# Ordering of the Vector engine's multiply and low-part split work within a slot of the hand-synchronised DLRM tower

A Trainium2 kernel in raw Bass, reviewed for correctness before it was run.

## The reference

~~~python
import numpy as np
import jax
import jax.numpy as jnp
def _softmax(x, axis=-1):
    return jax.nn.softmax(x, axis=axis)
def _gelu(x):
    return jax.nn.gelu(x, approximate=True)
def _silu(x):
    return jax.nn.silu(x)
def _sigmoid(x):
    return jax.nn.sigmoid(x)
def _layernorm(x, axis=-1, eps=1e-05):
    m = jnp.mean(x, axis=axis, keepdims=True)
    v = jnp.var(x, axis=axis, keepdims=True)
    return (x - m) / jnp.sqrt(v + eps)
def _scatter_add(tgt, idx, src, axis=0):
    return tgt.at[idx].add(src)
def _segment_sum(src, seg, n):
    return jax.ops.segment_sum(src, seg, n)
kernel_name = 'mk_dlrm_tower_d1_rec_r8_01dc1e'
def setup_inputs(seed: int=0):
    np.random.seed(seed)
    _w = jnp.asarray
    def _rec_inputs():
        import jax
        import jax.numpy as jnp
        _tk = jax.random.key(seed)
        dense_ctx = jax.random.normal(jax.random.fold_in(_tk, 190), (1024, 16), jnp.float32)
        ids = jnp.stack([jax.random.randint(jax.random.fold_in(_tk, 200 + f), (1024,), 0, v, jnp.int32) for f, v in enumerate([125000, 1250, 1000, 125000, 125000, 1250, 12500, 1250, 1000, 1000, 1250, 125000, 1250, 12500, 1250, 1250, 1000, 1000, 12500, 125000, 125000, 1250, 125000, 125000, 12500, 125000, 125000, 125000, 12500, 125000, 12500, 1000])], axis=1)
        tbl_0 = 0.05 * jax.random.normal(jax.random.fold_in(_tk, 500 + 0), (125000, 16), jnp.float32)
        tbl_1 = 0.05 * jax.random.normal(jax.random.fold_in(_tk, 500 + 1), (1250, 16), jnp.float32)
        tbl_2 = 0.05 * jax.random.normal(jax.random.fold_in(_tk, 500 + 2), (1000, 16), jnp.float32)
        tbl_3 = 0.05 * jax.random.normal(jax.random.fold_in(_tk, 500 + 3), (125000, 16), jnp.float32)
        tbl_4 = 0.05 * jax.random.normal(jax.random.fold_in(_tk, 500 + 4), (125000, 16), jnp.float32)
        tbl_5 = 0.05 * jax.random.normal(jax.random.fold_in(_tk, 500 + 5), (1250, 16), jnp.float32)
        tbl_6 = 0.05 * jax.random.normal(jax.random.fold_in(_tk, 500 + 6), (12500, 16), jnp.float32)
        tbl_7 = 0.05 * jax.random.normal(jax.random.fold_in(_tk, 500 + 7), (1250, 16), jnp.float32)
        tbl_8 = 0.05 * jax.random.normal(jax.random.fold_in(_tk, 500 + 8), (1000, 16), jnp.float32)
        tbl_9 = 0.05 * jax.random.normal(jax.random.fold_in(_tk, 500 + 9), (1000, 16), jnp.float32)
        tbl_10 = 0.05 * jax.random.normal(jax.random.fold_in(_tk, 500 + 10), (1250, 16), jnp.float32)
        tbl_11 = 0.05 * jax.random.normal(jax.random.fold_in(_tk, 500 + 11), (125000, 16), jnp.float32)
        tbl_12 = 0.05 * jax.random.normal(jax.random.fold_in(_tk, 500 + 12), (1250, 16), jnp.float32)
        tbl_13 = 0.05 * jax.random.normal(jax.random.fold_in(_tk, 500 + 13), (12500, 16), jnp.float32)
        tbl_14 = 0.05 * jax.random.normal(jax.random.fold_in(_tk, 500 + 14), (1250, 16), jnp.float32)
        tbl_15 = 0.05 * jax.random.normal(jax.random.fold_in(_tk, 500 + 15), (1250, 16), jnp.float32)
        tbl_16 = 0.05 * jax.random.normal(jax.random.fold_in(_tk, 500 + 16), (1000, 16), jnp.float32)
        tbl_17 = 0.05 * jax.random.normal(jax.random.fold_in(_tk, 500 + 17), (1000, 16), jnp.float32)
        tbl_18 = 0.05 * jax.random.normal(jax.random.fold_in(_tk, 500 + 18), (12500, 16), jnp.float32)
        tbl_19 = 0.05 * jax.random.normal(jax.random.fold_in(_tk, 500 + 19), (125000, 16), jnp.float32)
        tbl_20 = 0.05 * jax.random.normal(jax.random.fold_in(_tk, 500 + 20), (125000, 16), jnp.float32)
        tbl_21 = 0.05 * jax.random.normal(jax.random.fold_in(_tk, 500 + 21), (1250, 16), jnp.float32)
        tbl_22 = 0.05 * jax.random.normal(jax.random.fold_in(_tk, 500 + 22), (125000, 16), jnp.float32)
        tbl_23 = 0.05 * jax.random.normal(jax.random.fold_in(_tk, 500 + 23), (125000, 16), jnp.float32)
        tbl_24 = 0.05 * jax.random.normal(jax.random.fold_in(_tk, 500 + 24), (12500, 16), jnp.float32)
        tbl_25 = 0.05 * jax.random.normal(jax.random.fold_in(_tk, 500 + 25), (125000, 16), jnp.float32)
        tbl_26 = 0.05 * jax.random.normal(jax.random.fold_in(_tk, 500 + 26), (125000, 16), jnp.float32)
        tbl_27 = 0.05 * jax.random.normal(jax.random.fold_in(_tk, 500 + 27), (125000, 16), jnp.float32)
        tbl_28 = 0.05 * jax.random.normal(jax.random.fold_in(_tk, 500 + 28), (12500, 16), jnp.float32)
        tbl_29 = 0.05 * jax.random.normal(jax.random.fold_in(_tk, 500 + 29), (125000, 16), jnp.float32)
        tbl_30 = 0.05 * jax.random.normal(jax.random.fold_in(_tk, 500 + 30), (12500, 16), jnp.float32)
        tbl_31 = 0.05 * jax.random.normal(jax.random.fold_in(_tk, 500 + 31), (1000, 16), jnp.float32)
        _rk = jax.random.fold_in(_tk, 7)
        W_top1 = 0.0606339 * jax.random.normal(jax.random.fold_in(_tk, 801), (272, 512), jnp.float32)
        W_top2 = 0.0441942 * jax.random.normal(jax.random.fold_in(_tk, 802), (512, 256), jnp.float32)
        W_top3 = 0.0625 * jax.random.normal(jax.random.fold_in(_tk, 803), (256, 1), jnp.float32)
        b_top1 = jnp.zeros((512,), jnp.float32)
        b_top2 = jnp.zeros((256,), jnp.float32)
        return (dense_ctx, ids, tbl_0, tbl_1, tbl_2, tbl_3, tbl_4, tbl_5, tbl_6, tbl_7, tbl_8, tbl_9, tbl_10, tbl_11, tbl_12, tbl_13, tbl_14, tbl_15, tbl_16, tbl_17, tbl_18, tbl_19, tbl_20, tbl_21, tbl_22, tbl_23, tbl_24, tbl_25, tbl_26, tbl_27, tbl_28, tbl_29, tbl_30, tbl_31, W_top1, b_top1, W_top2, b_top2, W_top3)
    dense_ctx, ids, tbl_0, tbl_1, tbl_2, tbl_3, tbl_4, tbl_5, tbl_6, tbl_7, tbl_8, tbl_9, tbl_10, tbl_11, tbl_12, tbl_13, tbl_14, tbl_15, tbl_16, tbl_17, tbl_18, tbl_19, tbl_20, tbl_21, tbl_22, tbl_23, tbl_24, tbl_25, tbl_26, tbl_27, tbl_28, tbl_29, tbl_30, tbl_31, W_top1, b_top1, W_top2, b_top2, W_top3 = _rec_inputs()
    def _L0_rec_setup():
        import jax, jax.numpy as jnp
        import numpy as np
        NUM_FIELDS = 32
        EMBED_DIM = 16
        BATCH = 512
        CROSS_SIZES = [128, 128, 128]
        def _cin_forward(x, Ws, bs):
            x0 = x
            h = x
            xs = []
            n_layers = len(Ws)
            for i in range(n_layers):
                B, F, E = x0.shape
                G = h.shape[1]
                z = (x0[:, :, None, :] * h[:, None, :, :]).reshape(B, F * G, E)
                y = jax.nn.relu(jnp.einsum('oc,bce->boe', Ws[i], z) + bs[i][None, :, None])
                if i != n_layers - 1:
                    half = y.shape[1] // 2
                    x_keep, h = (y[:, :half, :], y[:, half:, :])
                else:
                    x_keep, h = (y, y)
                xs.append(x_keep)
            return jnp.sum(jnp.concatenate(xs, axis=1), axis=2)
        key = jax.random.key(seed)
        ks = jax.random.split(key, 8)
        x = jax.random.normal(ks[0], (BATCH, NUM_FIELDS, EMBED_DIM), dtype=jnp.float32)
        prev = NUM_FIELDS
        inp = {'x': x}
        for i, cs in enumerate(CROSS_SIZES):
            in_ch = NUM_FIELDS * prev
            scale = 1.0 / np.sqrt(in_ch)
            inp[f'W{i}'] = jax.random.uniform(ks[1 + 2 * i], (cs, in_ch), dtype=jnp.float32, minval=-scale, maxval=scale)
            inp[f'b{i}'] = jax.random.uniform(ks[2 + 2 * i], (cs,), dtype=jnp.float32, minval=-scale, maxval=scale)
            prev = cs // 2
        return inp
    _L0_rec_all = _L0_rec_setup()
    _L0_rec_in = {k: v for k, v in _L0_rec_all.items() if k in ('W0', 'b0', 'W1', 'b1', 'W2', 'b2')}
    del _L0_rec_all
    return {'dense_ctx': dense_ctx, 'ids': ids, 'tbl_0': tbl_0, 'tbl_1': tbl_1, 'tbl_2': tbl_2, 'tbl_3': tbl_3, 'tbl_4': tbl_4, 'tbl_5': tbl_5, 'tbl_6': tbl_6, 'tbl_7': tbl_7, 'tbl_8': tbl_8, 'tbl_9': tbl_9, 'tbl_10': tbl_10, 'tbl_11': tbl_11, 'tbl_12': tbl_12, 'tbl_13': tbl_13, 'tbl_14': tbl_14, 'tbl_15': tbl_15, 'tbl_16': tbl_16, 'tbl_17': tbl_17, 'tbl_18': tbl_18, 'tbl_19': tbl_19, 'tbl_20': tbl_20, 'tbl_21': tbl_21, 'tbl_22': tbl_22, 'tbl_23': tbl_23, 'tbl_24': tbl_24, 'tbl_25': tbl_25, 'tbl_26': tbl_26, 'tbl_27': tbl_27, 'tbl_28': tbl_28, 'tbl_29': tbl_29, 'tbl_30': tbl_30, 'tbl_31': tbl_31, 'W_top1': W_top1, 'b_top1': b_top1, 'W_top2': W_top2, 'b_top2': b_top2, 'W_top3': W_top3, 'L0_rec_W0': _L0_rec_in['W0'], 'L0_rec_b0': _L0_rec_in['b0'], 'L0_rec_W1': _L0_rec_in['W1'], 'L0_rec_b1': _L0_rec_in['b1'], 'L0_rec_W2': _L0_rec_in['W2'], 'L0_rec_b2': _L0_rec_in['b2']}
def reference(dense_ctx, ids, tbl_0, tbl_1, tbl_2, tbl_3, tbl_4, tbl_5, tbl_6, tbl_7, tbl_8, tbl_9, tbl_10, tbl_11, tbl_12, tbl_13, tbl_14, tbl_15, tbl_16, tbl_17, tbl_18, tbl_19, tbl_20, tbl_21, tbl_22, tbl_23, tbl_24, tbl_25, tbl_26, tbl_27, tbl_28, tbl_29, tbl_30, tbl_31, W_top1, b_top1, W_top2, b_top2, W_top3, L0_rec_W0, L0_rec_b0, L0_rec_W1, L0_rec_b1, L0_rec_W2, L0_rec_b2):
    import jax
    import jax.numpy as jnp
    def _L0_rec_ref(x, W0, b0, W1, b1, W2, b2):
        import jax, jax.numpy as jnp
        import numpy as np
        NUM_FIELDS = 32
        EMBED_DIM = 16
        BATCH = 512
        CROSS_SIZES = [128, 128, 128]
        def _cin_forward(x, Ws, bs):
            x0 = x
            h = x
            xs = []
            n_layers = len(Ws)
            for i in range(n_layers):
                B, F, E = x0.shape
                G = h.shape[1]
                z = (x0[:, :, None, :] * h[:, None, :, :]).reshape(B, F * G, E)
                y = jax.nn.relu(jnp.einsum('oc,bce->boe', Ws[i], z) + bs[i][None, :, None])
                if i != n_layers - 1:
                    half = y.shape[1] // 2
                    x_keep, h = (y[:, :half, :], y[:, half:, :])
                else:
                    x_keep, h = (y, y)
                xs.append(x_keep)
            return jnp.sum(jnp.concatenate(xs, axis=1), axis=2)
        return _cin_forward(x, [W0, W1, W2], [b0, b1, b2])
    e = jnp.stack([tbl_0[ids[:, 0]], tbl_1[ids[:, 1]], tbl_2[ids[:, 2]], tbl_3[ids[:, 3]], tbl_4[ids[:, 4]], tbl_5[ids[:, 5]], tbl_6[ids[:, 6]], tbl_7[ids[:, 7]], tbl_8[ids[:, 8]], tbl_9[ids[:, 9]], tbl_10[ids[:, 10]], tbl_11[ids[:, 11]], tbl_12[ids[:, 12]], tbl_13[ids[:, 13]], tbl_14[ids[:, 14]], tbl_15[ids[:, 15]], tbl_16[ids[:, 16]], tbl_17[ids[:, 17]], tbl_18[ids[:, 18]], tbl_19[ids[:, 19]], tbl_20[ids[:, 20]], tbl_21[ids[:, 21]], tbl_22[ids[:, 22]], tbl_23[ids[:, 23]], tbl_24[ids[:, 24]], tbl_25[ids[:, 25]], tbl_26[ids[:, 26]], tbl_27[ids[:, 27]], tbl_28[ids[:, 28]], tbl_29[ids[:, 29]], tbl_30[ids[:, 30]], tbl_31[ids[:, 31]]], axis=1)
    z = _L0_rec_ref(e, L0_rec_W0, L0_rec_b0, L0_rec_W1, L0_rec_b1, L0_rec_W2, L0_rec_b2)
    z = z.reshape(z.shape[0], -1)
    h = jnp.concatenate([z, dense_ctx], axis=1)
    h = jnp.maximum(h @ W_top1 + b_top1, 0.0)
    h = jnp.maximum(h @ W_top2 + b_top2, 0.0)
    y = h @ W_top3
    return y
_drawn_inputs = setup_inputs
def setup_inputs(seed=0):
    import zlib
    import numpy as np
    out = dict(_drawn_inputs(seed))
    spreads = {'b_top1': (0.0, 0.356), 'b_top2': (0.0, 0.402)}
    factors = {'tbl_0': 8.0,
     'tbl_1': 8.0,
     'tbl_2': 8.0,
     'tbl_3': 8.0,
     'tbl_4': 8.0,
     'tbl_5': 8.0,
     'tbl_6': 8.0,
     'tbl_7': 8.0,
     'tbl_8': 8.0,
     'tbl_9': 8.0,
     'tbl_10': 8.0,
     'tbl_11': 8.0,
     'tbl_12': 8.0,
     'tbl_13': 8.0,
     'tbl_14': 8.0,
     'tbl_15': 8.0,
     'tbl_16': 8.0,
     'tbl_17': 8.0,
     'tbl_18': 8.0,
     'tbl_19': 8.0,
     'tbl_20': 8.0,
     'tbl_21': 8.0,
     'tbl_22': 8.0,
     'tbl_23': 8.0,
     'tbl_24': 8.0,
     'tbl_25': 8.0,
     'tbl_26': 8.0,
     'tbl_27': 8.0,
     'tbl_28': 8.0,
     'tbl_29': 8.0,
     'tbl_30': 8.0,
     'tbl_31': 8.0,
     'L0_rec_W0': 8.0,
     'L0_rec_W1': 8.0,
     'L0_rec_W2': 8.0,
     'L0_rec_b0': 4.936,
     'L0_rec_b1': 7.234,
     'L0_rec_b2': 7.274}
    for name, (base, spread) in spreads.items():
        noise = np.random.default_rng([zlib.crc32(name.encode()), seed]).standard_normal(out[name].shape)
        drawn = base * np.exp(spread * noise) if base else spread * noise
        out[name] = jnp.asarray(drawn.astype(out[name].dtype))
    for name, factor in factors.items():
        out[name] = (out[name] * factor).astype(out[name].dtype)
    return out
~~~

## The kernel before

This version deadlocked:

~~~text
DeadlockException: Deadlock detected!
simulate(): machine quiescent with 29 timeline(s) still parked — deadlock:
  core 0 I-1070: parked on DeviceAcquire { device: Engine { engine: PE, component: WAIT_STAGE }, role: OTHER, parts: DeviceParts { mask: 65535, mode: 0 } }
  core 0 I-1070: parked on SemWait { wait: SyncWait { sync_type: semaphore, id: 137, ant_name: Some("s_high2"), wait_mode: sem_ge_imm, wait_value: Some(2), wait_reg: None }, receive_overhead_ns: 29 }
  core 0 I-1071: parked on DeviceAcquire { device: Engine { engine: PE, component: WAIT_STAGE }, role: OTHER, parts: DeviceParts { mask: 65535, mode: 0 } }
  core 0 I-1072: parked on DeviceAcquire { device: Engine { engine: PE, component: WAIT_STAGE }, role: OTHER, parts: DeviceParts { mask: 65535, mode: 0 } }
  core 0 I-1073: parked on DeviceAcquire { device: Engine { engine: PE, component: WAIT_STAGE }, role: OTHER, parts: DeviceParts { mask: 65535, mode: 0 } }
  core 0 I-1075: parked on DeviceAcquire { device: Engine { engine: PE, component: WAIT_STAGE }, role: OTHER, parts: DeviceParts { mask: 65535, mode: 0 } }
  core 0 I-1076: parked on DeviceAcquire { device: Engine { engine: PE, component: WAIT_STAGE }, role: OTHER, parts: DeviceParts { mask: 65535, mode: 0 } }
  core 0 I-1078: parked on DeviceAcquire { device: Engine { engine: PE, component: WAIT_STAGE }, role: OTHER, parts: DeviceParts { mask: 65535, mode: 0 } }
[cut]
~~~

~~~python
from contextlib import ExitStack
import concourse.bass as bass
from concourse import mybir
ALU = mybir.AluOpType
ACT = mybir.ActivationFunctionType
F32 = mybir.dt.float32
F32R = mybir.dt.float32r
I32 = mybir.dt.int32
U32 = mybir.dt.uint32
P = 128
FIELDS = 32
EMBED = 16
HALF = 64
QUAD = 4
COLS = QUAD * P
TILES_PER_BLOCK = EMBED // QUAD
ITEM = 2
GROUP = 4
CHUNKS = FIELDS * HALF // P
GROUPS = CHUNKS // GROUP
ITEMS = CHUNKS // ITEM
XROWS = FIELDS + FIELDS // 2
DENSE = 16
TOP1, TOP2 = 512, 256
def number(t):
    return TILES_PER_BLOCK * t[0] + t[1]
def after(t, n):
    return (t[0], t[1] + n)
def uses_of_parity(t):
    return TILES_PER_BLOCK // 2 * t[0] + t[1] // 2 + 1
TAIL = (0, -1)
SLOT = [(1, 0), (1, 1), (2, 0), (1, 2), (2, 1), (1, 3), TAIL, (0, 0), (2, 2), (1, 4), (0, 1),
        (2, 3), (1, 5), (2, 4), (1, 6), (2, 5), (1, 7), (2, 6), (2, 7)]
START = 2
WHOLE, BY_POOL, BY_DVE = range(3)
SPLIT = (BY_POOL, BY_DVE)
RING = (4, 4, 2)
RAW_RING = (None, 2, 1)
LOOKUPS_AFTER = (0, 1, 2, 1, 1, 2, 1)
def kind_of(item):
    if item[0] == 1:
        return WHOLE
    return BY_DVE if item[0] == 0 or item == (2, 6) else BY_POOL
def slot_items(n, tiles):
    tile = {0: n + 1, 1: n, 2: n - 1}
    return [x for x in SLOT if 0 <= tile[x[0]] < tiles]
def of_kind(items, kind):
    return [x for x in items if x != TAIL and kind_of(x) == kind]
class Plan:
    def __init__(self, tiles):
        self.tiles = tiles
        self.steady = [len(of_kind(SLOT, kind)) for kind in (WHOLE, *SPLIT)]
        assert all(TILES_PER_BLOCK * n % ring == 0 for n, ring in zip(self.steady, RING))
        assert all(TILES_PER_BLOCK * self.steady[kind] % RAW_RING[kind] == 0 for kind in SPLIT)
    def items(self, s):
        return slot_items(number(s), self.tiles) if isinstance(s[0], int) else SLOT
    def before(self, kind, n):
        return sum(len(of_kind(slot_items(m, self.tiles), kind)) for m in range(-1, n))
    def entry(self, s, item):
        kind = kind_of(item)
        rank = of_kind(self.items(s), kind).index(item)
        if isinstance(s[0], int):
            return self.before(kind, number(s)) + rank
        return TILES_PER_BLOCK * self.steady[kind] * s[0] + self.before(kind, s[1]) + rank
    def place(self, s, item, ring):
        kind = kind_of(item)
        if isinstance(s[0], int):
            return self.entry(s, item) % ring[kind]
        return (self.before(kind, s[1]) + of_kind(SLOT, kind).index(item)) % ring[kind]
def dlrm_tower(nc, dense_ctx, ids, tables, w_top1, b_top1, w_top2, b_top2, w_top3,
               w0, b0, w1, b1, w2, b2, xcols, out):
    batch = ids.shape[0]
    BLOCKS = batch // P
    TILES = BLOCKS * TILES_PER_BLOCK
    assert len(tables) == FIELDS
    plan = Plan(TILES)
    LAST0, LAST1, LAST2 = (0, GROUP // ITEM - 1), (1, ITEMS - 1), (2, ITEMS - 1)
    with ExitStack() as ctx:
        def sb(name, shape, dt=F32):
            return ctx.enter_context(nc.sbuf_tensor(name, shape, dt))
        def ps(name, shape):
            return ctx.enter_context(nc.psum_tensor(name, shape, F32))
        def sem(name):
            return ctx.enter_context(nc.semaphore(name))
        w0T_high = sb("w0T_high", [P, GROUP, P], F32R)
        w0T_low = sb("w0T_low", [P, GROUP, P], F32R)
        w0T_tail = sb("w0T_tail", [FIELDS, P])
        w1T = sb("w1T", [P, CHUNKS, P])
        w2T_high = sb("w2T_high", [P, CHUNKS, P], F32R)
        w2T_low = sb("w2T_low", [P, CHUNKS, P], F32R)
        wt3 = sb("wt3", [P, TOP2 // P])
        ident = sb("ident", [P, P])
        bias0 = sb("bias0", [P, 1])
        bias1 = sb("bias1", [P, 1])
        bias_sum = sb("bias_sum", [P, 2])
        neg_bias = sb("neg_bias", [P, 2])
        bias_all = sb("bias_all", [P, 2])
        bt1 = sb("bt1", [P, TOP1 // P])
        bt2 = sb("bt2", [P, TOP2 // P])
        ids_sb = sb("ids_sb", [P, BLOCKS, FIELDS], I32)
        ids_now = sb("ids_now", [P, FIELDS], I32)
        looked_up = sb("looked_up", [P, FIELDS, EMBED])
        emb = sb("emb", [P, FIELDS, EMBED])
        four_times = sb("four_times", [P, QUAD, GROUP, FIELDS])
        xrows = sb("xrows", [XROWS, COLS])
        shifted = sb("shifted", [P, GROUP, COLS])
        shifted_tail = sb("shifted_tail", [FIELDS, COLS])
        spread = [sb(f"spread{p}", [P, CHUNKS, COLS]) for p in range(2)]
        prod = [sb(f"prod{r}", [P, ITEM, COLS]) for r in range(RING[WHOLE])]
        prod_tail = sb("prod_tail", [FIELDS, COLS])
        unsplit = [None] + [[sb(f"unsplit{kind}{r}", [P, ITEM, COLS]) for r in range(RAW_RING[kind])]
                            for kind in SPLIT]
        high = [None] + [[sb(f"high{kind}{r}", [P, ITEM, COLS], F32R) for r in range(RING[kind])]
                         for kind in SPLIT]
        low = [None] + [[sb(f"low{kind}{r}", [P, ITEM, COLS], F32R) for r in range(RING[kind])]
                        for kind in SPLIT]
        acc_kept = sb("acc_kept", [P, COLS])
        acc_last = sb("acc_last", [P, COLS])
        z_kept = sb("z_kept", [P, batch])
        z_last = sb("z_last", [P, batch])
        y0 = ps("y0", [P, COLS])
        y1 = ps("y1", [P, COLS])
        y2 = [ps(f"y2_{p}", [P, COLS]) for p in range(2)]
        h0 = [ps(f"h0_{p}", [P, COLS]) for p in range(2)]
        h1 = ps("h1", [P, COLS])
        xT = ps("xT", [P, COLS])
        prep = [bank[:, :].rearrange("p (a b) -> p a b", b=P) for bank in y2]
        s_ids = sem("s_ids")
        s_w0 = sem("s_w0")
        s_w1 = sem("s_w1")
        s_w2 = sem("s_w2")
        s_dense = sem("s_dense")
        s_biases = sem("s_biases")
        s_top_w = sem("s_top_w")
        s_top_b = sem("s_top_b")
        s_ones = sem("s_ones")
        s_ident = sem("s_ident")
        s_neg = sem("s_neg")
        s_sym = sem("s_sym")
        s_turned = sem("s_turned")
        s_stored = sem("s_stored")
        s_w_high = sem("s_w_high")
        s_denseT = sem("s_denseT")
        s_now = sem("s_now")
        s_block = sem("s_block")
        s_looked = sem("s_looked")
        s_emb = sem("s_emb")
        s_four = sem("s_four")
        s_xT = sem("s_xT")
        s_xrows = sem("s_xrows")
        s_xcols = sem("s_xcols")
        s_shifted = sem("s_shifted")
        s_spread = [[sem(f"s_spread{p}{g}") for g in range(GROUPS)] for p in range(2)]
        s_made = [sem(f"s_made{kind}") for kind in (WHOLE, *SPLIT)]
        s_high = [None] + [sem(f"s_high{kind}") for kind in SPLIT]
        s_low = [None] + [sem(f"s_low{kind}") for kind in SPLIT]
        s_used = [sem(f"s_used{kind}") for kind in (WHOLE, *SPLIT)]
        s_tail = sem("s_tail")
        s_tail_used = sem("s_tail_used")
        s_h0 = sem("s_h0")
        s_h1 = sem("s_h1")
        s_sum0 = sem("s_sum0")
        s_sum1 = sem("s_sum1")
        s_sum2 = sem("s_sum2")
        s_fold = sem("s_fold")
        s_z = sem("s_z")
        s_top = sem("s_top")
        s_relu = sem("s_relu")
        s_row = sem("s_row")
        s_out = sem("s_out")
        flat = lambda ap: ap.rearrange("p a b -> p (a b)")
        w1_raw = flat(spread[0][:, 0:4, :])
        w2_raw = flat(spread[0][:, 4:8, :])
        w0_raw = flat(spread[0][:, 8:10, :])
        w0_wide = flat(spread[0][:, 10:14, :])
        w0_dist = flat(spread[0][:, 14:16, :])
        hidden1 = spread[0][:, 0:8, :]
        wt1 = spread[0][:, 8:10, :]
        wt2 = flat(spread[0][:, 10:12, :]).rearrange("p (c n) -> p c n", n=TOP2)
        wt1_dense = spread[0][0:DENSE, 12, :]
        denseT = flat(spread[0][0:DENSE, 13:15, :])
        dense_raw = spread[0][:, 15, 0:BLOCKS * DENSE]
        hidden2 = spread[1]
        y_rows = [acc_kept, acc_last]
        PREP_GROUPS = 2 + 2 * GROUPS
        block = ctx.enter_context(nc.Block())
        @block.sync
        def _(sp):
            sp.dma_start(ids_sb[:, :, :], ids.rearrange("(n p) f -> p n f", p=P)).then_inc(s_ids, 16)
            sp.dma_start(w0_raw, w0[:, :]).then_inc(s_w0, 16)
            sp.dma_start(w1_raw[0:HALF, :], w1[HALF:P, :]).then_inc(s_w1, 16)
            sp.dma_start(w1_raw[HALF:P, :], w1[0:HALF, :]).then_inc(s_w1, 16)
            sp.dma_start(w2_raw, w2[:, :]).then_inc(s_w2, 16)
            for to, of in ((bias0[HALF:P, :], b0[HALF:P]), (bias1[0:HALF, :], b1[HALF:P]),
                           (bias_all[0:HALF, 0:1], b0[0:HALF]), (bias_all[HALF:P, 0:1], b1[0:HALF]),
                           (bias_all[:, 1:2], b2)):
                sp.dma_start(to, of.rearrange("(p a) -> p a", a=1)).then_inc(s_biases, 16)
            def load_factors(t):
                sp.wait_ge(s_xrows, number(t) + 1)
                sp.dma_start(xcols[number(t)], xrows[:, :]).then_inc(s_xcols, 16)
                sp.wait_ge(s_xcols, 16 * (number(t) + 1))
                x = xcols[number(t)]
                for j in range(GROUP):
                    sp.dma_start(shifted[FIELDS * j:FIELDS * (j + 1), :, :],
                                 bass.AP(x.tensor, x.offset + j * COLS,
                                         [[COLS, FIELDS], [GROUP * COLS, GROUP], [1, COLS]])
                                 ).then_inc(s_shifted, 16)
                sp.dma_start(shifted_tail[:, :], x[FIELDS // 2:XROWS, :]).then_inc(s_shifted, 16)
                k = t[1]
                for g in range(GROUPS):
                    if not (isinstance(t[0], int) and number(t) < 2):
                        item = (2, GROUP // ITEM * (g + 1) - 1)
                        sp.wait_ge(s_made[kind_of(item)], plan.entry(after(t, -1), item) + 1)
                    for half in range(2):
                        sp.dma_start(spread[k % 2][HALF * half:HALF * (half + 1), GROUP * g:GROUP * (g + 1), :],
                                     bass.AP(x.tensor, x.offset + (2 * GROUP * g + half) * COLS,
                                             [[0, HALF], [2 * COLS, GROUP], [1, COLS]])
                                     ).then_inc(s_spread[k % 2][g], 16)
            sp.dma_start(wt3[:, :], w_top3.rearrange("(c p) n -> p (c n)", p=P), allow_slow_non_contiguous=True).then_inc(s_top_b, 16)
            sp.dma_start(bt1[:, :], b_top1.rearrange("(c p) -> p c", p=P), allow_slow_non_contiguous=True).then_inc(s_top_b, 16)
            sp.dma_start(bt2[:, :], b_top2.rearrange("(c p) -> p c", p=P), allow_slow_non_contiguous=True).then_inc(s_top_b, 16)
            sp.wait_ge(s_stored, PREP_GROUPS)
            load_factors((0, 0))
            load_factors((0, 1))
            load_factors((0, 2))
            with sp.Fori(0, BLOCKS - 1) as i:
                for k in range(START, START + TILES_PER_BLOCK):
                    load_factors((i, k + 1))
            load_factors((BLOCKS - 1, START + 1))
            sp.wait_ge(s_made[kind_of(LAST2)], plan.entry((BLOCKS - 1, TILES_PER_BLOCK - 1), LAST2) + 1)
            sp.dma_start(dense_raw.rearrange("p (n c) -> p n c", c=DENSE),
                         dense_ctx.rearrange("(n p) c -> p n c", p=P)).then_inc(s_dense, 16)
            sp.dma_start(wt1, w_top1[0:2 * P, :].rearrange("(c p) n -> p c n", p=P)).then_inc(s_top_w, 16)
            sp.dma_start(wt1_dense, w_top1[2 * P:2 * P + DENSE, :]).then_inc(s_top_w, 16)
            sp.dma_start(wt2, w_top2.rearrange("(c p) n -> p c n", p=P)).then_inc(s_top_w, 16)
            for n in range(2):
                sp.wait_ge(s_row, n + 1)
                sp.dma_start(out.rearrange("b a -> a b")[:, TOP1 * n:TOP1 * (n + 1)],
                             y_rows[n][0:1, :]).then_inc(s_out, 16)
            sp.wait_ge(s_out, 32)
        @block.gpsimd
        def _(pool):
            pool.memset(ident[:, :], 0.0).then_inc(s_ones, 1)
            pool.wait_ge(s_ones, 1)
            pool.affine_select(out=ident[:, :], in_=ident[:, :], compare_op=ALU.not_equal, fill=1.0,
                               base=0, pattern=[[-1, P]], channel_multiplier=1).then_inc(s_ident, 1)
            pool.wait_ge(s_ids, 16)
            def next_ids(b):
                pool.tensor_copy(ids_now[:, :], ids_sb[:, bass.ds(b, 1), :]).then_inc(s_now, 1)
                pool.wait_ge(s_now, b + 1)
                pool.sem_inc(s_block, 1)
            def begin(b):
                pool.wait_ge(s_looked, 16 * FIELDS * b)
                pool.wait_ge(s_emb, b)
                next_ids(b)
            def look_up(f):
                pool.indirect_dma_start(
                    out=looked_up[:, f, :], out_offset=None, in_=tables[f][:, :],
                    in_offset=bass.IndirectOffsetOnAxis(ap=ids_now[:, f:f + 1].bitcast(U32), axis=0),
                ).then_inc(s_looked, 16)
            def split_low(s, item):
                e, kind = plan.entry(s, item), BY_POOL
                pool.wait_ge(s_high[kind], e + 1)
                r = plan.place(s, item, RING)
                pool.tensor_tensor(low[kind][r][:, :, :], unsplit[kind][plan.place(s, item, RAW_RING)][:, :, :],
                                   high[kind][r][:, :, :].bitcast(F32), ALU.subtract).then_inc(s_low[kind], 1)
            def slot(s):
                quarter = (s[1] + 2) % TILES_PER_BLOCK
                b = s[0] + (s[1] + 2) // TILES_PER_BLOCK + 1
                left = list(range(FIELDS // TILES_PER_BLOCK)) if not isinstance(b, int) or b < BLOCKS else []
                mine = of_kind(plan.items(s), BY_POOL)
                for n, item in enumerate(mine):
                    split_low(s, item)
                    if n == 1 and left and quarter == 0:
                        begin(b)
                    if n >= 1:
                        for _ in range(LOOKUPS_AFTER[n]):
                            if left:
                                look_up(FIELDS // TILES_PER_BLOCK * quarter + left.pop(0))
                for f in left:
                    look_up(FIELDS // TILES_PER_BLOCK * quarter + f)
            next_ids(0)
            for f in range(FIELDS):
                look_up(f)
            begin(1)
            for f in range(FIELDS // TILES_PER_BLOCK):
                look_up(f)
            for k in range(-1, START):
                slot((0, k))
            with pool.Fori(0, BLOCKS - 2) as i:
                for k in range(START, START + TILES_PER_BLOCK):
                    slot((i, k))
            for k in range(START, 2 * TILES_PER_BLOCK + 1):
                slot((BLOCKS - 2, k))
        @block.tensor
        def _(pe):
            def turn(n, chunks, rows, source):
                if n >= 2:
                    pe.wait_ge(s_stored, n - 1)
                for c in range(chunks):
                    last = pe.transpose(prep[n % 2][0:rows, c, :], source(c), ident[:, :])
                last.then_inc(s_turned, 1)
            pe.wait_ge(s_ident, 1)
            pe.wait_ge(s_sym, 6)
            turn(0, GROUP, P, lambda c: w0_dist[:, P * c:P * (c + 1)])
            turn(1, 1, FIELDS, lambda c: w0_dist[:, P * GROUP:P * GROUP + FIELDS])
            pe.wait_ge(s_w1, 32)
            for g in range(GROUPS):
                turn(2 + g, GROUP, P, lambda c: w1_raw[:, P * (GROUP * g + c):P * (GROUP * g + c + 1)])
            pe.wait_ge(s_w2, 16)
            for g in range(GROUPS):
                turn(2 + GROUPS + g, GROUP, P, lambda c: w2_raw[:, P * (GROUP * g + c):P * (GROUP * g + c + 1)])
            pe.wait_ge(s_stored, PREP_GROUPS)
            def turn_x(t):
                pe.wait_ge(s_four, number(t) + 1)
                if not (isinstance(t[0], int) and number(t) == 0):
                    pe.wait_ge(s_xrows, number(t))
                    pe.wait_ge(s_made[kind_of(LAST0)], plan.entry(after(t, -2), LAST0) + 1)
                for e in range(QUAD):
                    last = pe.transpose(xT[:, P * e:P * (e + 1)],
                                        four_times[:, e, :, :].rearrange("p a f -> p (a f)"), ident[:, :])
                last.then_inc(s_xT, 1)
            def accumulator(s, layer):
                return y2[(s[1] - 1) % 2] if layer == 2 else (y0, y1)[layer]
            def begin_layer(s, layer):
                if layer == 0:
                    pe.wait_ge(s_h0, number(s) + 1)
                    pe.wait_ge(s_sum0, number(s) + 1)
                elif layer == 1:
                    pe.wait_ge(s_h1, number(s))
                    pe.wait_ge(s_sum1, number(s))
                elif not isinstance(s[0], int) or number(s) >= 2:
                    pe.wait_ge(s_sum2, number(s) - 2)
            def multiply(s, item):
                layer, n = item
                y = accumulator(s, layer)
                if item == TAIL:
                    begin_layer(s, 0)
                    pe.wait_ge(s_tail, number(s) + 2)
                    pe.matmul(y[:, :], w0T_tail[:, :], prod_tail[:, :], start=True, stop=False).then_inc(s_tail_used, 1)
                    return
                if n == 0 and layer > 0:
                    begin_layer(s, layer)
                e, kind = plan.entry(s, item), kind_of(item)
                if kind == WHOLE:
                    z = prod[plan.place(s, item, RING)]
                    pe.wait_ge(s_made[kind], e + 1)
                    for c in range(ITEM):
                        last = pe.matmul(y[:, :], w1T[:, ITEM * n + c, :], z[:, c, :], start=(n == 0 and c == 0),
                                         stop=(item == LAST1 and c == ITEM - 1))
                    last.then_inc(s_used[kind], 1)
                else:
                    z = high[kind][plan.place(s, item, RING)]
                    pe.wait_ge(s_high[kind], e + 1)
                    for c in range(ITEM):
                        for w in ((w0T_high, w0T_low) if layer == 0 else (w2T_high, w2T_low)):
                            pe.matmul(y[:, :], w[:, ITEM * n + c, :], z[:, c, :],
                                      start=(layer == 2 and n == 0 and c == 0 and w is w2T_high), stop=False)
            def multiply_low(s, item):
                layer, n = item
                kind = kind_of(item)
                z = low[kind][plan.place(s, item, RING)]
                pe.wait_ge(s_low[kind], plan.entry(s, item) + 1)
                for c in range(ITEM):
                    last = pe.matmul(accumulator(s, layer)[:, :], (w0T_high if layer == 0 else w2T_high)[:, ITEM * n + c, :],
                                     z[:, c, :], start=False, stop=(item in (LAST0, LAST2) and c == ITEM - 1))
                last.then_inc(s_used[kind], 1)
            def slot(s):
                items = plan.items(s)
                nxt = after(s, 2)
                turn_after = (2, 4) if (2, 4) in items else items[-1]
                waiting = None
                for item in items:
                    multiply(s, item)
                    if waiting:
                        multiply_low(s, waiting)
                    waiting = item if item != TAIL and kind_of(item) != WHOLE else None
                    if item == turn_after and (not isinstance(s[0], int) or number(nxt) < TILES):
                        if waiting and item == items[-1]:
                            multiply_low(s, waiting)
                            waiting = None
                        turn_x(nxt)
                if waiting:
                    multiply_low(s, waiting)
            turn_x((0, 0))
            for k in range(-1, START):
                slot((0, k))
            with pe.Fori(0, BLOCKS - 1) as i:
                for k in range(START, START + TILES_PER_BLOCK):
                    slot((i, k))
            for k in range(START, TILES_PER_BLOCK + 1):
                slot((BLOCKS - 1, k))
            banks = [y0, y1, h0[0], h1, xT, h0[1]]
            pe.wait_ge(s_dense, 16)
            pe.wait_ge(s_h1, TILES)
            for b in range(BLOCKS):
                last = pe.transpose((y0, xT)[b // GROUP][0:DENSE, P * (b % GROUP):P * (b % GROUP + 1)],
                                    dense_raw[:, DENSE * b:DENSE * (b + 1)], ident[:, :])
            last.then_inc(s_denseT, 1)
            pe.wait_ge(s_denseT, 2)
            pe.wait_ge(s_z, 2 * BLOCKS)
            pe.wait_ge(s_top_w, 3 * 16)
            pe.wait_ge(s_top_b, 3 * 16)
            step = 0
            for n in range(2):
                rows = slice(TOP1 * n, TOP1 * (n + 1))
                for m in range(TOP1 // P):
                    if step >= len(banks):
                        pe.wait_ge(s_relu, step - len(banks) + 1)
                    bank = banks[step % len(banks)]
                    cols = slice(P * m, P * (m + 1))
                    pe.matmul(bank[:, :], wt1[:, 0, cols], z_kept[:, rows], start=True, stop=False)
                    pe.matmul(bank[:, :], wt1[:, 1, cols], z_last[:, rows], start=False, stop=False)
                    pe.matmul(bank[:, :], wt1_dense[:, cols], denseT[:, rows],
                              start=False, stop=True).then_inc(s_top, 1)
                    step += 1
            for n in range(2):
                pe.wait_ge(s_relu, TOP1 // P * (n + 1))
                for m in range(TOP2 // P):
                    pe.wait_ge(s_relu, step - len(banks) + 1)
                    bank = banks[step % len(banks)]
                    for c in range(TOP1 // P):
                        last = pe.matmul(bank[:, :], wt2[:, c, P * m:P * (m + 1)],
                                         hidden1[:, TOP1 // P * n + c, :], start=(c == 0), stop=(c == TOP1 // P - 1))
                    last.then_inc(s_top, 1)
                    step += 1
            for n in range(2):
                pe.wait_ge(s_relu, 2 * TOP1 // P + TOP2 // P * (n + 1))
                for c in range(TOP2 // P):
                    last = pe.matmul(y2[n][0:1, :], wt3[:, c:c + 1],
                                     hidden2[:, TOP2 // P * n + c, :], start=(c == 0), stop=(c == TOP2 // P - 1))
                last.then_inc(s_top, 1)
        @block.scalar
        def _(act):
            act.wait_ge(s_biases, 5 * 16)
            def take_rows(t):
                b = t[0] + t[1] // TILES_PER_BLOCK
                act.wait_ge(s_looked, 16 * FIELDS * (b + 1))
                act.copy(emb[:, :, :], looked_up[:, :, :]).then_inc(s_emb, 1)
            def repeat_fields(t):
                q = t[1] % TILES_PER_BLOCK
                act.wait_ge(s_emb, t[0] + t[1] // TILES_PER_BLOCK + 1)
                act.wait_ge(s_xT, number(t))
                act.copy(four_times[:, :, :, :],
                         emb[:, :, QUAD * q:QUAD * (q + 1)].rearrange("p f e -> p e f").unsqueeze(2).to_broadcast(
                             [P, QUAD, GROUP, FIELDS])).then_inc(s_four, 1)
            def take_x(t):
                act.wait_ge(s_xT, number(t) + 1)
                act.wait_ge(s_xcols, 16 * number(t))
                act.copy(xrows[:, :], xT[0:XROWS, :]).then_inc(s_xrows, 1)
            def go_on(h, y, half, bias, s_h):
                lanes = slice(half * HALF, half * HALF + HALF)
                for to in (slice(0, HALF), slice(HALF, P)):
                    last = act.activation(h[to, :], y[lanes, :], ACT.Relu, bias=bias[lanes, :])
                last.then_inc(s_h, 1)
            def split_high(s, item):
                e, kind = plan.entry(s, item), kind_of(item)
                act.wait_ge(s_made[kind], e + 1)
                if not isinstance(e, int) or e >= RING[kind]:
                    act.wait_ge(s_used[kind], e - RING[kind] + 1)
                act.copy(high[kind][plan.place(s, item, RING)][:, :, :],
                         unsplit[kind][plan.place(s, item, RAW_RING)][:, :, :]).then_inc(s_high[kind], 1)
            def slot(s):
                items = plan.items(s)
                nxt = after(s, 2)
                more = not isinstance(s[0], int) or number(nxt) < TILES
                ready_after = (2, 0) if (2, 0) in items else None
                if more and not ready_after:
                    if nxt[1] % TILES_PER_BLOCK == 0:
                        take_rows(nxt)
                    repeat_fields(nxt)
                for item in items:
                    if item != TAIL and kind_of(item) != WHOLE:
                        split_high(s, item)
                    if more and item == ready_after:
                        if nxt[1] % TILES_PER_BLOCK == 0:
                            take_rows(nxt)
                        repeat_fields(nxt)
                if LAST0 in items:
                    act.wait_ge(s_used[kind_of(LAST0)], plan.entry(s, LAST0) + 1)
                    go_on(h0[(s[1] + 1) % 2], y0, 1, bias0, s_h0)
                if more:
                    take_x(nxt)
                if LAST1 in items:
                    act.wait_ge(s_used[WHOLE], plan.entry(s, LAST1) + 1)
                    if LAST2 in items:
                        act.wait_ge(s_made[kind_of(LAST2)], plan.entry(s, LAST2) + 1)
                    go_on(h1, y1, 0, bias1, s_h1)
            take_rows((0, 0))
            repeat_fields((0, 0))
            take_x((0, 0))
            for k in range(-1, START):
                slot((0, k))
            with act.Fori(0, BLOCKS - 1) as i:
                for k in range(START, START + TILES_PER_BLOCK):
                    slot((i, k))
            for k in range(START, TILES_PER_BLOCK + 1):
                slot((BLOCKS - 1, k))
            banks = [y0, y1, h0[0], h1, xT, h0[1]]
            act.wait_ge(s_top_b, 3 * 16)
            act.wait_ge(s_denseT, 1)
            act.copy(denseT[:, 0:TOP1], y0[0:DENSE, :])
            act.copy(denseT[:, TOP1:2 * TOP1], xT[0:DENSE, :]).then_inc(s_denseT, 1)
            step = 0
            for n in range(2):
                for m in range(TOP1 // P):
                    act.wait_ge(s_top, step + 1)
                    act.activation(hidden1[:, TOP1 // P * n + m, :], banks[step % len(banks)][:, :], ACT.Relu,
                                   bias=bt1[:, m:m + 1]).then_inc(s_relu, 1)
                    step += 1
            for n in range(2):
                for m in range(TOP2 // P):
                    act.wait_ge(s_top, step + 1)
                    act.activation(hidden2[:, TOP2 // P * n + m, :], banks[step % len(banks)][:, :], ACT.Relu,
                                   bias=bt2[:, m:m + 1]).then_inc(s_relu, 1)
                    step += 1
            for n in range(2):
                act.wait_ge(s_top, step + 1)
                act.copy(y_rows[n][0:1, :],
                         y2[n][0:1, :]).then_inc(s_row, 1)
                step += 1
        @block.vector
        def _(dve):
            wide = w0_wide.rearrange("p (f g) -> p f g", g=2 * FIELDS)
            raw = w0_raw.rearrange("p (f g) -> p f g", g=FIELDS)
            dve.wait_ge(s_w0, 16)
            for n in range(2):
                dve.tensor_tensor(wide[:, :, FIELDS * n:FIELDS * (n + 1)], raw, raw.rearrange("p f g -> p g f"),
                                  ALU.add).then_inc(s_sym, 1)
            dve.wait_ge(s_sym, 2)
            def diagonal(ap, width, start, count):
                return bass.AP(ap.tensor, ap.offset + start, [list(ap.ap[0]), [width + 1, count]])
            H = FIELDS // 2
            dve.tensor_copy(w0_dist[:, FIELDS:FIELDS * H].rearrange("p (d f) -> p d f", f=FIELDS),
                            bass.AP(w0_wide.tensor, w0_wide.offset + 1,
                                    [list(w0_wide.ap[0]), [1, H - 1], [2 * FIELDS + 1, FIELDS]])).then_inc(s_sym, 1)
            dve.tensor_copy(w0_dist[:, 0:FIELDS], diagonal(w0_raw, FIELDS, 0, FIELDS)).then_inc(s_sym, 1)
            dve.tensor_copy(w0_dist[:, FIELDS * H:FIELDS * H + H],
                            diagonal(w0_raw, FIELDS, H, H)).then_inc(s_sym, 1)
            dve.tensor_copy(w0_dist[:, FIELDS * H + H:FIELDS * (H + 1)],
                            diagonal(w0_raw, FIELDS, H * FIELDS, H)).then_inc(s_sym, 1)
            homes = [w0T_high[:, :, :], w0T_tail[:, :]]
            homes += [w1T[:, GROUP * g:GROUP * (g + 1), :] for g in range(GROUPS)]
            homes += [w2T_high[:, GROUP * g:GROUP * (g + 1), :] for g in range(GROUPS)]
            lows = {0: w0T_low[:, :, :]}
            lows.update({2 + GROUPS + g: w2T_low[:, GROUP * g:GROUP * (g + 1), :] for g in range(GROUPS)})
            for n, home in enumerate(homes):
                dve.wait_ge(s_turned, n + 1)
                source = prep[1][0:FIELDS, 0, :] if n == 1 else prep[n % 2]
                if n in lows:
                    dve.tensor_copy(home, source).then_inc(s_w_high, 1)
                    dve.wait_ge(s_w_high, sorted(lows).index(n) + 1)
                    dve.tensor_tensor(lows[n], source, home.bitcast(F32), ALU.subtract).then_inc(s_stored, 1)
                else:
                    dve.tensor_copy(home, source).then_inc(s_stored, 1)
            dve.wait_ge(s_biases, 5 * 16)
            dve.tensor_scalar(neg_bias[:, :], bias_all[:, :], -1.0, None, ALU.mult).then_inc(s_neg, 1)
            dve.tensor_scalar(bias_sum[:, :], bias_all[:, :], float(EMBED), None, ALU.mult).then_inc(s_neg, 1)
            dve.wait_ge(s_neg, 2)
            dve.wait_ge(s_stored, PREP_GROUPS)
            def multiply(s, item):
                layer, n = item
                t = after(s, {0: 1, 1: 0, 2: -1}[layer])
                if item == TAIL:
                    dve.wait_ge(s_shifted, 16 * (GROUP + 1) * (number(t) + 1))
                    dve.wait_ge(s_xT, number(t) + 1)
                    dve.wait_ge(s_tail_used, number(t))
                    dve.tensor_tensor(prod_tail[:, :], shifted_tail[:, :], xT[0:FIELDS, :],
                                      ALU.mult).then_inc(s_tail, 1)
                    return
                x = shifted if layer == 0 else spread[t[1] % 2]
                b = (xT, h0[t[1] % 2], h1)[layer]
                if layer == 1:
                    if n == 0:
                        dve.wait_ge(s_h0, number(t) + 1)
                    if n % (GROUP // ITEM) == 0:
                        dve.wait_ge(s_spread[t[1] % 2][n // (GROUP // ITEM)], 32 * uses_of_parity(t))
                if item == (2, 0):
                    dve.wait_ge(s_h1, number(t) + 1)
                e, kind = plan.entry(s, item), kind_of(item)
                if kind == WHOLE:
                    if not isinstance(e, int) or e >= RING[kind]:
                        dve.wait_ge(s_used[kind], e - RING[kind] + 1)
                    z = prod[plan.place(s, item, RING)]
                else:
                    if not isinstance(e, int) or e >= RAW_RING[kind]:
                        dve.wait_ge(s_low[kind], e - RAW_RING[kind] + 1)
                    z = unsplit[kind][plan.place(s, item, RAW_RING)]
                dve.tensor_tensor(z[:, :, :], x[:, ITEM * n:ITEM * (n + 1), :],
                                  b[:, :].unsqueeze(1).to_broadcast([P, ITEM, COLS]), ALU.mult).then_inc(s_made[kind], 1)
            def split_low(s, item):
                e, kind = plan.entry(s, item), BY_DVE
                dve.wait_ge(s_high[kind], e + 1)
                r = plan.place(s, item, RING)
                dve.tensor_tensor(low[kind][r][:, :, :], unsplit[kind][plan.place(s, item, RAW_RING)][:, :, :],
                                  high[kind][r][:, :, :].bitcast(F32), ALU.subtract).then_inc(s_low[kind], 1)
            def add_up(acc, y, lanes, col, t, s_sum):
                if t[1] % TILES_PER_BLOCK == 0:
                    dve.tensor_scalar(acc[lanes, :], y[lanes, :], neg_bias[lanes, col:col + 1], None,
                                      ALU.max).then_inc(s_sum, 1)
                else:
                    dve.wait_ge(s_sum, number(t))
                    dve.scalar_tensor_tensor(out=acc[lanes, :], in0=y[lanes, :],
                                             scalar=neg_bias[lanes, col:col + 1], in1=acc[lanes, :],
                                             op0=ALU.max, op1=ALU.add).then_inc(s_sum, 1)
            def fold(acc, z, col, t, s_sum):
                b = t[0] + t[1] // TILES_PER_BLOCK
                dve.wait_ge(s_sum, number(t) + 1)
                dve.tensor_tensor(acc[:, 0:COLS // 2], acc[:, 0:COLS // 2], acc[:, COLS // 2:COLS],
                                  ALU.add).then_inc(s_fold, 1)
                dve.wait_ge(s_fold, 2 * b + col + 1)
                dve.scalar_tensor_tensor(out=z[:, bass.ds(P * b, P)], in0=acc[:, 0:P],
                                         scalar=bias_sum[:, col:col + 1], in1=acc[:, P:2 * P],
                                         op0=ALU.add, op1=ALU.add).then_inc(s_z, 1)
            KEPT0, KEPT1, ALL = slice(0, HALF), slice(HALF, P), slice(0, P)
            def sum0(t):
                dve.wait_ge(s_used[kind_of(LAST0)], plan.entry(after(t, -1), LAST0) + 1)
                add_up(acc_kept, y0, KEPT0, 0, t, s_sum0)
            def sum1(t):
                dve.wait_ge(s_used[WHOLE], plan.entry(t, LAST1) + 1)
                add_up(acc_kept, y1, KEPT1, 0, t, s_sum1)
                if t[1] % TILES_PER_BLOCK == TILES_PER_BLOCK - 1:
                    dve.wait_ge(s_sum0, number(t) + 1)
                    fold(acc_kept, z_kept, 0, t, s_sum1)
            def sum2(t):
                dve.wait_ge(s_used[kind_of(LAST2)], plan.entry(after(t, 1), LAST2) + 1)
                add_up(acc_last, y2[t[1] % 2], ALL, 1, t, s_sum2)
                if t[1] % TILES_PER_BLOCK == TILES_PER_BLOCK - 1:
                    fold(acc_last, z_last, 1, t, s_sum2)
            def slot(s):
                waiting = None
                for item in plan.items(s):
                    multiply(s, item)
                    if waiting:
                        split_low(s, waiting)
                    waiting = item if item != TAIL and kind_of(item) == BY_DVE else None
                    if item == (2, 0):
                        sum1(after(s, -1))
                    if item == (1, 2):
                        sum0(s)
                    if item == (2, 3) and s[1] >= START:
                        sum2(after(s, -2))
                if waiting:
                    split_low(s, waiting)
            for k in range(-1, START):
                slot((0, k))
            with dve.Fori(0, BLOCKS - 1) as i:
                for k in range(START, START + TILES_PER_BLOCK):
                    slot((i, k))
            for k in range(START, TILES_PER_BLOCK + 1):
                slot((BLOCKS - 1, k))
            sum2((BLOCKS - 1, TILES_PER_BLOCK - 1))
TABLES = FIELDS
def kernel(**inputs):
    import numpy as np
    import concourse.bacc as bacc
    from concourse.bass_utils import run_bass_kernel_spmd
    nc = bacc.Bacc("TRN2", target_bir_lowering=False, num_devices=1)
    arrays = {}
    def dram(name):
        a = np.ascontiguousarray(inputs[name])
        arrays["in_" + name] = a
        return nc.dram_tensor("in_" + name, a.shape, mybir.dt.from_np(a.dtype), kind="ExternalInput").ap()
    batch = inputs["ids"].shape[0]
    tiles = batch // P * TILES_PER_BLOCK
    tables = [dram(f"tbl_{f}") for f in range(TABLES)]
    xcols = nc.dram_tensor("xcols", (tiles, XROWS, COLS), F32, kind="Internal").ap()
    out = nc.dram_tensor("out", (batch, 1), F32, kind="ExternalOutput").ap()
    dlrm_tower(nc, dram("dense_ctx"), dram("ids"), tables, dram("W_top1"), dram("b_top1"),
               dram("W_top2"), dram("b_top2"), dram("W_top3"), dram("L0_rec_W0"), dram("L0_rec_b0"),
               dram("L0_rec_W1"), dram("L0_rec_b1"), dram("L0_rec_W2"), dram("L0_rec_b2"), xcols, out)
    result = run_bass_kernel_spmd(nc, [arrays], core_ids=[0])
    return result.results[0]["out"]
~~~

## The change

The kernel pipelines three CIN layers over 32 tiles. Layers 0 and 2 run as split fp32r products: a rounded high part from ScalarE and a remainder from GpSimd or VectorE. VectorE normally delays its own remainder by one item, so that ScalarE has time to produce the high part. The change makes VectorE finish a pending remainder before it multiplies another item of its own kind, because that kind has a single unsplit buffer.

~~~diff
--- before.py
+++ after.py
@@ -629,12 +629,16 @@
                     fold(acc_last, z_last, 1, t, s_sum2)
             def slot(s):
                 waiting = None
                 for item in plan.items(s):
+                    mine = item != TAIL and kind_of(item) == BY_DVE
+                    if waiting and mine:
+                        split_low(s, waiting)
+                        waiting = None
                     multiply(s, item)
                     if waiting:
                         split_low(s, waiting)
-                    waiting = item if item != TAIL and kind_of(item) == BY_DVE else None
+                    waiting = item if mine else None
                     if item == (2, 0):
                         sum1(after(s, -1))
                     if item == (1, 2):
                         sum0(s)
~~~

## The check

The check is the build for the chip, then a run in the instruction-level simulator with its race detector on. The run must end, and the outputs must be finite and agree with the reference within bounds. The ways it can end:

A. it passes
B. a data race: two accesses to the same memory (SBUF, PSUM or DRAM) that nothing orders, a PSUM bank conflict among them
C. a semaphore race: a wait that different increments can meet, or an increment or clear that is not ordered with a wait and can change what the wait sees
D. deadlock or hang: instructions wait on each other for ever, whether the build finds the cycle, the simulator stops, or the run times out
E. NaN or inf turns up in an output or on the way
F. wrong values: finite, but they differ from the reference by more than the check allows
G. a read of memory that was never written or still holds another tile's data, or an access out of bounds
H. the build refuses the kernel: no space, an operand or instruction that the hardware rules do not allow, or a check of the builder such as low-precision accumulation
I. the chip stops the program with an error

## The review, before the run

**The changed order.** `RAW_RING = (None, 2, 1)` gives BY_DVE one unsplit buffer, and its items are (0,0), (0,1) and (2,6).
- Slot -1 holds only TAIL, (0,0), (0,1). Before, the multiply of (0,1) waited `s_low[2] >= 1` while the split that raises it stood after it. ScalarE could never make high number 2, which matches the parked `s_high2 >= 2`.
- Now `if waiting and mine` issues split_low(0,0) first. It needs `s_high[2] >= 1`, which needs only the first product. Then (0,1) multiplies, and the closing `if waiting` splits it. PE receives highs 1 and 2, lows 1 and 2.
- Slot 0 has (1,4) between (0,0) and (0,1). Full slots 1 to 30 have (2,2),(1,4) there, and (2,7) follows (2,6). Slots 31 and 32 have only (2,6). No other slot changes order.

**Further deadlock, start.** PE's turn_x((0,1)) needs `s_four >= 2`, `s_xrows >= 1` and `s_made[2] >= 2`, all reachable. ScalarE's go_on waits `s_used[2] >= 2`; PE's low pass of (0,1) precedes turn_x. TAIL of slot 0 needs `s_shifted >= 160`, `s_xT >= 2` and `s_tail_used >= 1`, all from slot -1.

**Steady slot.**
- (1,4) needs (1,0) used. PE starts (1,0) after `s_sum1 >= n`, which VectorE raises right after (2,0).
- High of (2,6) needs (0,0) used, and PE does that low pass after (2,2).
- High of (2,4) needs (2,0) used; (2,7) needs (2,2) used.
- PE TAIL needs sum0, issued after (1,2).
- Pool's begin(b) waits `s_emb >= b`. take_rows comes after the high of (2,0), and its lookups were issued by the previous slot.
- SP blocks in load_factors(t) on layer 2 of slot t-1, but issues `shifted` before those waits.

**Counts.** Steady entries are 8, 7, 3; 32%4, 28%4, 12%2 and 28%2 are all zero. Slots -1 and 0 contribute two BY_DVE entries each, so slot 1 starts at 4 and slot 2 at 7. `before` uses the same numbers. Loops cover slots 2..29, and 30..32 are static; Pool covers 2..25, then 26..32. Loads cover tiles 0..31. `s_fold` alternates kept and last, and `s_z` ends at 16.

**SBUF reuse.**
- high/low: `s_used[kind] >= e - RING + 1`. unsplit: `s_low`, which itself follows `s_high`.
- spread: `s_made` of (2,2g+1) from two tiles earlier, same parity.
- shifted: `s_xrows` follows `s_xT`, which follows `s_made` of LAST0, so only one tile's five DMAs share `s_shifted` at once.
- xrows by `s_xcols`; four_times by `s_xT`; looked_up and ids_now by the waits in begin.

**PSUM.** Eight one-bank tensors fill it.
- xT: take_x precedes VectorE's reads through xrows, xcols and shifted. PE overwrites after `s_xrows` and LAST0.
- y0: `s_h0`, `s_sum0`; y1: `s_h1`, `s_sum1`; y2: `s_sum2 >= n-2`.
- ScalarE's go_on reads of y0 and y1 precede sum0 and sum1, because (1,0) and (2,0) wait `s_h0` and `s_h1`.
- h1 is rewritten only after `s_made` of LAST2.

**Tail.** spread[0] is reloaded after slot 31's (2,7); slot 32 reads spread[1]. Bank reuse waits `s_relu`. `s_z` orders y1, h1, y2, hidden2 and the output rows.

**Numerics and layout.** Distances 0..16 of W0 match the 48 xrows, and W1's halves are swapped to suit go_on and KEPT1. Only low-times-low is dropped. The sum of max(y,-b) plus 16b equals the summed relu.

**Build.** The earlier version reached simulation with the same tensors and instruction forms.

**Least trusted place.** The reset in add_up overwrites acc_kept after fold's last read with only VectorE program order between them. That is a write after a read on one in-order engine. go_on's first activation likewise relies on the second one's increment. Loop trips never ran in the deadlocked version, so they rest on this count alone.

Chances: A 78%, B 7%, C 2%, D 5%, E 1%, F 5%, G 1%, H 1%, I 0%.

Forecast: A

## The result

The version failed with a data race.

~~~text
RaceCondition: Single-core race (core 0)
WRITE(acc_kept) without proper synchronization with prior op READ(acc_kept) which is DVE instruction #122, but this WRITE is only synchronized with DVE instructions through #121.
Prior Instruction I-3160 : DVE TensorScalarPtr out=[dt.float32@z_kept_set:R[DVE_tmp_3158][[1024, 128], [1, 128]]] in=[dt.float32@acc_kept_set:[[512, 128], [1, 128]], dt.float32@bias_sum_set:[[2, 128], [1, 1]], dt.float32@acc_kept_set+128:[[512, 128], [1, 128]]] op0=AluOpType.add reverse0=False op1=AluOpType.add reverse1=False apply_transpose=False is_tensor_scalar_addr=False is_scalar_tensor_tensor=True is_tensor_tensor_scan=False negate_second_output=False  update:S[s_z]++1
Current Instruction I-3167 : DVE TensorScalarPtr wait:S[s_used2]>=R[DVE_tmp_3086] out=[dt.float32@acc_kept_set:[[512, 64], [1, 512]]] in=[dt.float32@y0_set:[[512, 64], [1, 512]], dt.float32@neg_bias_set:[[2, 64], [1, 1]]] op0=AluOpType.max reverse0=False op1=AluOpType.bypass reverse1=False apply_transpose=False is_tensor_scalar_addr=False is_scalar_tensor_tensor=False is_tensor_tensor_scan=False negate_second_output=False  update:S[s_sum0]++1
~~~

## The repair

A later version passed the same check. Against the failing version:

~~~diff
--- before.py
+++ after.py
@@ -596,6 +596,9 @@
                                   high[kind][r][:, :, :].bitcast(F32), ALU.subtract).then_inc(s_low[kind], 1)
             def add_up(acc, y, lanes, col, t, s_sum):
                 if t[1] % TILES_PER_BLOCK == 0:
+                    b = t[0] + t[1] // TILES_PER_BLOCK
+                    if not isinstance(b, int) or b > 0:
+                        dve.wait_ge(s_z, 2 * b - 1 + col)
                     dve.tensor_scalar(acc[lanes, :], y[lanes, :], neg_bias[lanes, col:col + 1], None,
                                       ALU.max).then_inc(s_sum, 1)
                 else:
~~~

## Why

**The pair.** The tool names two VectorE instructions. I-3160 reads `acc_kept` and writes `z_kept`, adds `bias_sum` and raises `s_z`. That is the second instruction of `fold`, the `scalar_tensor_tensor`. I-3167 writes 64 partitions of `acc_kept` from `y0` with `max`, waits on `s_used2` and raises `s_sum0`. That is the plain `dve.tensor_scalar(acc[lanes, :], y[lanes, :], neg_bias[lanes, col:col + 1], None, ALU.max)` branch of `add_up`, called from `sum0`.

**Where they meet.** `sum1(after(s, -1))` runs after item (2,0) and folds when its tile index is 3 modulo 4. In the loop that is k = 4. In the same slot, `if item == (1, 2): sum0(s)` has tile index 4. Four modulo four is zero, so it takes the overwriting branch. Only the multiply of (1,2) stands between the two.

**The count.** VectorE's data instructions can be numbered.
- Preparation has 6 for W0, 15 stores (10 homes plus 5 low parts) and 2 bias scalings, which makes 23.
- Slots -1, 0 and 1 have 5, 14 and 24, and end at 28, 42 and 66.
- Slots 2 and 3 have 25 each, and end at 116.
- Slot 4 has (1,0), (1,1) and (2,0) as 117 to 119. The accumulating `add_up` is 120, the two halves of `fold` are 121 and 122, and the multiply of (1,2) is 123.

The message's #122 is therefore the fold's last read in the first loop trip, i = 0, k = 4. The overwrite follows as #124.

**Why "through #121".** Inside `fold`, `dve.wait_ge(s_fold, 2 * b + col + 1)` covers #121. After that no wait in front of the overwrite depends on #122.
- The multiply of (1,2) waits for `s_used` of a ring entry from the previous slot and for a spread load.
- `sum0` waits for `s_used2` of (0,1), also multiplied in the previous slot.
- `s_z`, the increment that #122 itself raises, is waited on only by the tensor engine after its loop.

**Not a result of the change.** The diff edits only the order of `split_low` in VectorE's `slot`. It removed the deadlock that stopped the earlier version on its second `s_high2` wait, and the run then reached older code. The run stopped at the race, so the deadlock repair is borne out only that far by this run. The later version ran to the end.

**The repair.** `dve.wait_ge(s_z, 2 * b - 1 + col)` makes the overwrite wait for the read's own increment. The kept fold of block b brings `s_z` to 2b+1 and the last fold brings it to 2b+2. Before block b, column 0 therefore needs 2b-1 and column 1 needs 2b, which is what the line asks. At the reported place b = 1 and col = 0, so it waits for 1, raised by #122. The increment stands earlier in the same queue, so the wait cannot deadlock. The guard `b > 0` skips the statically known first block. In `sum2` at i = 0 the value is 0, which is met at once. This is a real ordering, not a suppression, and the whole hunk belongs to it.

**Not settled.** The message covers only `acc_kept`. The overwrite of `acc_last` comes a whole slot after its fold, so the ring's waits on later products probably order it already. Whether the checker would have accepted it without the new wait was not run. The wait in `sum1` adds nothing, because `sum0` of the same tile has already passed the same value.

## On a chip

Harm on a chip is not shown. The Trainium skill, "VectorE: DVE Perf Modes", measures stale data between two instructions of this engine for a read after a write, gone with one intervening VectorE instruction. Here the order is a write after a read, with the multiply of (1,2) between, so the objection may be the checker's alone; no page or run shown measures this case.

## The review in hindsight

The review named the very pair and then cleared it: "That is a write after a read on one in-order engine." It gave B only 7% and forecast A. The unchecked assumption was that VectorE program order would satisfy the race detector for this kind of hazard.

The code argued against that. `multiply` waits `s_low[kind]` before it rewrites `unsplit`, and for BY_DVE both the last reader, `split_low`, and the writer run on VectorE. So the kernel guards a same-engine write after a read there with a semaphore. For a read after a write, `add_up` and `fold` also wait on `s_sum` and `s_fold`, which VectorE itself raises. Searching for `s_z` would have shown a single wait, on the tensor engine after the loop, so only a wait that follows from a later VectorE increment could order the overwrite, and none stands between the two.

The second suspicion, that go_on's first activation relies on the increment of the second, was rightly let pass: the later version kept it and passed. The deadlock trace and entry counts agree with the run as far as it went.

## What to carry to other kernels

In hand-synchronised code, treat program order between two compute instructions of one engine other than the tensor engine as no ordering for the race detector, for a write after a read as well. For each accumulator that is reset, find the last reader's semaphore and a wait on it before the resetting write, or a chain of waits that comes after that reader, or, where reader and writer are on one engine, an explicit drain of it between the two. When a change cures a deadlock, review all the code behind the old stopping point as new, because the deadlocked run did not reach it.
